# A change to a kernel

A Trainium2 kernel in raw Bass. Each change is traced through the code before it is run; then its result is given, and at the end why.

## The inputs

The reference program's inputs, by name, type and shape:

~~~text
x: float32 [4, 512, 512]
fside_BxSx1_0: float32 [4, 512, 1]
cond_2048: float32 [4, 512]
L1_cond_W_emb: float32 [512, 1024]
L1_cond_b_emb: float32 [1024]
L1_cond_g_norm: float32 [512]
L1_cond_W_qkv: float32 [512, 1536]
L1_cond_g_q: float32 [32]
L1_cond_g_k: float32 [32]
L1_cond_W_out: float32 [512, 512]
L2_cond_W_ih: float32 [512, 1536]
L2_cond_W_hh: float32 [512, 1536]
L2_cond_b_ih: float32 [1536]
L2_cond_b_hh: float32 [1536]
~~~

## The kernel

This version passes the check below. Parts that the changes do not touch are left out, as marked.

~~~python
from contextlib import ExitStack
import concourse.bass as bass
from concourse import mybir
from concourse.alu_op_type import AluOpType as ALU
FP32 = mybir.dt.float32
FP16 = mybir.dt.float16
INT32 = mybir.dt.int32
INT16 = mybir.dt.int16
UINT16 = mybir.dt.uint16
ACT = mybir.ActivationFunctionType
AX = mybir.AxisListType
P = 128
B, S, D = 4, 512, 512
NT = S // P
NC = D // P
TOPK = 5120
HEADS = 16
DH = D // HEADS
HPG = P // DH
QK = 2 * HEADS
GATES = 3
EPS = 1e-6
LOWEST = -3.0e38
N_VALUES = S * D
PER = NT * D
HIGH_BITS, LOW_BITS = 15, 16
FIRST_HIGH = B
FIRST_ABOVE = FIRST_HIGH + B * HIGH_BITS
FIRST_LOW = FIRST_ABOVE + B
COUNTS = FIRST_LOW + B * LOW_BITS
UNITS = [(g, t, pair) for g in range(NC) for t in range(NT) for pair in range(2)]
AHEAD = 2
TURNS = 2 * NT
STEPS_PER_CHUNK = 32
CHUNKS = S // STEPS_PER_CHUNK
FAR = 2.0 ** 24
COPIES = 5
SEMAPHORES = """
x_in0 x_in1 x_in2 x_in3 side_in small_in w_hh_in w_emb_in w_qkv_in w_out_in w_ih_in grid_in out0 out1 out2 out3
const weighted exp_rows diagonal keys_act keys_dve
prepared sums absmax w_high w_low
mask_made mask_summed sum_copied counted ranked bound based highs lows
pivot zeros gt_sign equal quota places prefix taken masked
row_power row_root row_rms diagonals x_turned normed_turned x_cols x_normed
projected qk_square qk_rows head_power values head_root qk_normed keys_gained
stack_high stack_low stack_turned heads_act heads_dve
scores neg_top exp probs_turned probs_act probs_dve pv inv_weight inv_spread inv_spread_act inv_turned inv_cols out_cols
w_out plus_o plus_w_out x_most ih_most ih_scale ih_parts
gru_ready gru_first gates_in_sum gates_in x_scale x_high x_low rows_sum rows_out grid sampling x3
r_productsA z_productsA n_productsA r_productsB z_productsB n_productsB
rsumA zsumA nlineA rsigA zsigA tanhA keepA zhA highA lineA lowA stateA putA
rsumB zsumB nlineB rsigB zsigB tanhB keepB zhB highB lineB lowB stateB putB
last_rows last_taken_act last_taken_dve
""".split()
def sampling_job(j):
    b, r = divmod(j, 24)
    return (b, r, None) if r < 12 else (b, 12 + (r - 12) % 3, (r - 12) // 3)
def count_kind(n):
    if n < FIRST_HIGH:
        return "sign", 0, n
    if n < FIRST_ABOVE:
        return ("high", *divmod(n - FIRST_HIGH, B))
    if n < FIRST_LOW:
        return "above", 0, n - FIRST_ABOVE
    return ("low", *divmod(n - FIRST_LOW, B))
def bounds_before(n):
    return min(max(n, FIRST_HIGH), FIRST_ABOVE) - FIRST_HIGH + max(n - FIRST_LOW, 0)
def has_base(n):
    kind, i, _ = count_kind(n)
    return kind == "high" and i < HIGH_BITS - 1 or kind == "low" and i < LOW_BITS - 1
def bases_before(n):
    return sum(has_base(m) for m in range(n))
def grid_count(b, r, k):
    return 20 * b + (r + 1 if r < 12 else 12 + 2 * k + r - 11)
def side_groups(q):
    made = [("gates", q + 1, j) for j in range(12)] if q + 1 < CHUNKS else []
    rows = [("rows", i) for i in range(4 * q - 16, 4 * q - 12) if i >= 0]
    out = []
    for i in range(4):
        out += made[3 * i:3 * i + 3] + rows[i:i + 1]
    return out
def side_table():
    table, number = {}, 12
    for q in range(CHUNKS):
        s = q * STEPS_PER_CHUNK
        for group in side_groups(q):
            table[s] = (group, 0, number % 2)
            table[s + 1] = (group, 1, number % 2)
            s += 2
            number += 1
    return table
SIDE = side_table()
BANK_USE = [("gates", 0, j) for j in range(12)] + [SIDE[s][0] for s in sorted(SIDE) if SIDE[s][1] == 0]
def add_table():
    queue, table = [], {}
    for s in range(S):
        if (s + 1) % P == 0:
            queue += [(s // P, b, k) for b in range(B) for k in range(NC)]
        if queue and s + 1 < S:
            table[s] = queue.pop(0)
    return table
ADDS = add_table()
def side_taken(s, bank_use):
    kind, *args = BANK_USE[bank_use]
    return ("gates_in", 12 * args[0] + args[1] + 1) if kind == "gates" else ("rows_out", args[0] + 1)
class Kernel:
    def __init__(self, nc, ctx, args):
        self.nc, self.ctx = nc, ctx
        (self.d_x, self.d_fside, self.d_cond, self.d_w_emb, self.d_b_emb, self.d_g_norm, self.d_w_qkv, self.d_g_q, self.d_g_k,
         self.d_w_out, self.d_w_ih, self.d_w_hh, self.d_b_ih, self.d_b_hh, self.d_out) = args
        self.sem = {n: ctx.enter_context(nc.semaphore(n)) for n in SEMAPHORES}
        self.psum = ctx.enter_context(nc.psum_tensor("psum", [P, 8, 512], FP32))
        self.banks = [self.psum[:, i] for i in range(8)]
        kib = {"rows": 32, "cols": 32, "work": 32.25, "cond": 8, "w_a": 24, "w_out": 8, "w_b": 24,
               "w_hh": 24, "scratch": 16}
        self.regions = {n: ctx.enter_context(nc.sbuf_tensor(f"region_{n}", [P, int(k * 256)], FP32))
                        for n, k in kib.items()}
        self.layout()
    def view(self, region, at_kib, dtype, *shape):
        n = 1
        for s in shape:
            n *= s
        words = n * {FP32: 4, INT32: 4, FP16: 2, INT16: 2, UINT16: 2}[dtype] // 4
        flat = self.regions[region][:, int(at_kib * 256):int(at_kib * 256) + words]
        if dtype is not FP32:
            flat = flat.bitcast(dtype)
        names = " ".join(f"d{i}" for i in range(len(shape)))
        sizes = {f"d{i}": s for i, s in enumerate(shape[1:], 1)}
        return flat.rearrange(f"p ({names}) -> p {names}", **sizes) if len(shape) > 1 else flat
    def small(self, name, *shape, dtype=FP32):
        return self.ctx.enter_context(self.nc.sbuf_tensor(name, [P, *shape], dtype))
    def bank(self, i, *shape, at=0):
        n = 1
        for s in shape:
            n *= s
        names = " ".join(f"d{j}" for j in range(len(shape)))
        sizes = {f"d{j}": s for j, s in enumerate(shape[1:], 1)}
        flat = self.banks[i][:, at:at + n]
        return flat.rearrange(f"p ({names}) -> p {names}", **sizes) if len(shape) > 1 else flat
    def layout(self):
        view, small = self.view, self.small
# ... lines 142 to 146 left out
        self.half = small("half", 1)
        self.minus_half = small("minus_half", 1)
        self.before = small("before", P)
        self.feature = small("feature", NC)
        self.x = view("rows", 0, FP32, B, NT, D)
        self.cond_rows = view("cond", 0, FP32, B, D)
# ... lines 153 to 160 left out
        self.w_hh_raw = [view(region, at, FP32, GATES * D) for region, at in
                         (("scratch", 0), ("scratch", 6), ("cols", 26), ("w_b", 18))]
        self.w_emb = view("cols", 0, FP32, NC, 2 * D)
        self.w_qkv = view("w_a", 0, FP32, NC, GATES * D)
        self.w_out = view("w_out", 0, FP32, NC, D)
# ... lines 166 to 191 left out
        self.uhalves = [f.bitcast(UINT16).rearrange("p (n two) -> p n two", two=2) for f in self.flat]
        self.masks = [view("cols", 4 * b, FP16, PER // P, P) for b in range(B)]
        self.counts = small("counts", B, dtype=FP16)
        self.enough = small("enough", B)
# ... lines 196 to 215 left out
        self.row_eq = small("row_eq", B)
        self.squares = view("cols", 30, FP32, D)
        self.row_power = small("row_power", B, NT)
        self.row_rms = small("row_rms", B, NT)
        self.xT = view("cols", 0, FP32, NC, B, S)
        self.diagonal = view("work", 24, FP32, NT, P)
        self.qk = view("work", 0, FP32, NT, QK, DH)
        self.sq_qk = view("work", 24, FP32, QK, DH)
        self.stacks_of = [[view("work", 28, FP16, HEADS, 4, DH), view(*place, FP16, HEADS, 4, DH)]
                          for place in (("cond", 0), ("rows", 0), ("rows", 8), ("rows", 16))]
        self.probs = [view("rows", 8 * b, FP32, 4, S) for b in range(B)]
        self.probT = view("work", 0, FP32, HPG, NT, S)
# ... lines 228 to 241 left out
        self.ih = [small(f"ih_{x}", 1) for x in ("absmax", "power", "scale", "unscale")]
        self.place = view("cond", 0, FP32, B, D)
        self.whole = view("w_b", 0, FP32, B, D)
        self.as_int = view("w_b", 8, INT32, B, D)
        self.w0 = view("w_b", 8, FP32, B, D)
        self.right = view("w_b", 16, FP32, B, D)
        self.sampling = view("rows", 0, FP32, B, NC, D)
        self.part = view("scratch", 12, FP32, 2, D)
        self.state = view("work", 0, FP32, S + 1, NC, B)
        self.gates_in = view("scratch", 0, FP32, 2, 2 * GATES * 2, B, STEPS_PER_CHUNK)
        self.bias_in = small("bias_in", 2, GATES, 2)
        self.parts = [[small(f"parts{parity}{half}", 2, B, 2, dtype=FP16) for half in "AB"] for parity in range(2)]
        self.rz = [small(f"rz{h}", 2, 2, B) for h in "AB"]
        self.z = [small(f"z{h}", 2, B) for h in "AB"]
# ... lines 256 to 267 left out
    def slots(self, i):
        return self.bank(i, COPIES, 2, B, 4)
R_BANK, Z_BANK, N_BANK, SIDE_BANK = (0, 3), (1, 4), (2, 5), (6, 7)
def sp_program(e, k):
# ... lines 272 to 295 left out
    e.wait_ge(s["pv"], 2 * NC * B)
    e.dma_start(k.place.rearrange("p b d -> p (b d)"),
                k.d_cond.rearrange("b d -> (b d)").partition_broadcast(P)).then_inc(s["grid_in"], 16)
    for group in range(3 * B):
        tile, b = divmod(group, B)
        slot = group % 4
        e.wait_ge(s["rows_out"], 4 * (group + 1))
# ... lines 303 to 309 left out
def pool_program(e, k):
# ... lines 311 to 322 left out
    e.affine_select(out=k.before[:], in_=k.ones[:], compare_op=ALU.is_gt, fill=0.0, base=0, pattern=[[1, P]],
                    channel_multiplier=-1).then_inc(s["const"], 1)
    e.iota(k.feature[:], [[P, NC]], base=0, channel_multiplier=1, allow_small_or_imprecise_dtypes=True).then_inc(s["const"], 1)
    for b in range(B):
        for t in range(NT):
# ... lines 328 to 357 left out
    for c in range(NC):
        for g in range(GATES):
            cols = slice(g * D, (g + 1) * D)
            w, n = k.w_ih[:, c, cols], 3 * (GATES * c + g)
            e.tensor_tensor(w, w, k.ih[2][:].broadcast_to([P, D]), ALU.mult).then_inc(s["ih_parts"], 1)
            e.wait_ge(s["ih_parts"], n + 1)
            e.tensor_copy(k.w_ih16[:, 0, c, cols], w).then_inc(s["ih_parts"], 1)
            e.wait_ge(s["ih_parts"], n + 2)
            e.tensor_tensor(k.w_ih16[:, 1, c, cols], w, k.w_ih16[:, 0, c, cols], ALU.subtract).then_inc(s["ih_parts"], 1)
    pool_out_adds(e, k, B - 1)
    pool_gru(e, k)
def pool_keys(e, k, b, t):
    s = k.sem
    n = NT * b + t
    e.wait_ge(s["qk_normed"], n + 1)
    if n == 0:
        e.wait_ge(s["prepared"], 22)
    e.tensor_tensor(k.qk[:, t, HEADS:], k.qk[:, t, HEADS:], k.gain[:].unsqueeze(1).broadcast_to([P, HEADS, DH]),
                    ALU.mult).then_inc(s["keys_gained"], 1)
def pool_out_adds(e, k, b):
    s = k.sem
    e.wait_ge(s["out_cols"], NC * (b + 1))
    e.wait_ge(s["x_cols"], NC * (b + 1))
    for m in range(NC):
        e.tensor_tensor(k.xT[:, m, b], k.xT[:, m, b], k.oT[:, m], ALU.add).then_inc(s["plus_o"], 1)
def pool_gru(e, k):
    s = k.sem
    for half in range(2):
        e.memset(k.mix[half][:], 1.0).then_inc(s["gru_ready"], 1)
        e.memset(k.keep[half][:], 0.0).then_inc(s["gru_ready"], 1)
    e.wait_ge(s["gru_ready"], 4)
    for half in range(2):
        e.memset(k.mix[half][:, :, :, 0], 0.0).then_inc(s["gru_ready"], 1)
    e.wait_ge(s["x_most"], NC * B + 1)
    e.partition_all_reduce(k.xs[0][:], k.x_most_all[:], P, bass.bass_isa.ReduceOp.max).then_inc(s["absmax"], 1)
    for st in range(S):
        pool_zh(e, k, st, 0)
        pool_zh(e, k, st, 1)
        pool_state(e, k, st, 0)
        pool_state(e, k, st, 1)
        if st < 96:
            b, r, c = sampling_job(st)
            if r == 14:
                to = k.sampling[:, b, c]
                n = 2 * (NC * b + c)
                e.wait_ge(s["grid"], grid_count(b, 13, c))
                e.tensor_tensor(to, to, k.part[:, c % 2], ALU.add).then_inc(s["sampling"], 1)
                e.wait_ge(s["sampling"], n + 1)
                e.tensor_tensor(to[:, c * P:(c + 1) * P], to[:, c * P:(c + 1) * P], k.ident[:], ALU.add).then_inc(s["sampling"], 1)
def pool_zh(e, k, st, half):
    s = k.sem
    h = "AB"[half]
    e.wait_ge(s[f"zsig{h}"], st + 1)
    if st:
        e.wait_ge(s[f"line{h}"], st)
    e.tensor_tensor(k.add[half][:, :, :, 1], k.z[half][:], k.line[half][:, :, :, 1], ALU.mult).then_inc(s[f"zh{h}"], 1)
def pool_state(e, k, st, half):
    s = k.sem
    h = "AB"[half]
    e.wait_ge(s[f"line{h}"], st + 1)
    e.tensor_copy(k.state[:, st + 1, 2 * half:2 * half + 2], k.line[half][:, :, :, 1]).then_inc(s[f"state{h}"], 1)
def act_program(e, k):
    s = k.sem
    e.dma_start(k.cond_rows.rearrange("p b d -> p (b d)"),
                k.d_cond.rearrange("b d -> (b d)").partition_broadcast(P)).then_inc(s["side_in"], 16)
    for b in range(B):
        e.dma_start(k.fside[:, b], k.d_fside[b].rearrange("(t p) o -> p (t o)", p=P),
                    allow_slow_non_contiguous=True).then_inc(s["side_in"], 16)
    for b in range(B):
        e.wait_ge(s["weighted"], 7 * b + 1)
        for t in range(NT):
            e.activation(k.v[:, b, t], k.x[:, b, t], ACT.Exp, bias=k.neg_max[:, b, t:t + 1],
                         accum_out=k.total[:, b, t:t + 1]).then_inc(s["exp_rows"], 1)
        if b:
            act_keys(e, k, b - 1, NT)
    act_keys(e, k, B - 1, NT // 2)
    act_search(e, k)
    e.wait_ge(s["pivot"], 4)
    e.wait_ge(s["w_low"], NC * GATES)
    for b in range(B):
# ... lines 438 to 449 left out
def act_keys(e, k, b, tiles):
    s = k.sem
    e.wait_ge(s["diagonal"], 4 * b + tiles)
    e.activation(k.keys[:, b, :tiles * D], k.halves[b][:, :tiles * D, 1], ACT.Copy).then_inc(s["keys_act"], 1)
def act_search(e, k):
    s = k.sem
    for n in range(COUNTS):
        act_copy_sum(e, k, n)
        if n and has_base(n - 1):
            act_base(e, k, n - 1)
        i, odd = divmod(n - 2 * FIRST_HIGH, 2)
        if odd == 0 and 0 <= i < NC * GATES:
            act_high_weights(e, k, *divmod(i, GATES))
def act_copy_sum(e, k, n):
    s = k.sem
    b = n % B
    e.wait_ge(s["mask_summed"], n + 1)
    e.activation(k.counts[:, b:b + 1], k.bank(b, 2)[:, 0:1], ACT.Copy).then_inc(s["sum_copied"], 1)
def act_base(e, k, n):
    s = k.sem
    b = n % B
    e.wait_ge(s["bound"], bounds_before(n) + 1)
    e.activation(k.base[:, b:b + 1], k.bound[:, b:b + 1], ACT.Identity, scale=k.two[:], bias=k.minus_half[:]).then_inc(s["based"], 1)
def weight_blocks(k, c, g):
    raw = k.w_hh_raw[c][:, g * D:(g + 1) * D].rearrange("p (m c n) -> p m c n", m=2, c=2)
    high, low = (k.w16[:, part, c].rearrange("p (m g c) n -> p m g c n", m=2, g=GATES)[:, :, g] for part in range(2))
    return raw, high, low
def act_high_weights(e, k, c, g):
    s = k.sem
    raw, high, _ = weight_blocks(k, c, g)
    e.wait_ge(s["prepared"], 13)
    e.activation(high, raw, ACT.Copy, scale=k.w_scale[:]).then_inc(s["w_high"], 1)
def act_row_scales(e, k, b):
    s = k.sem
    for t in range(NT):
        n = NT * b + t
        e.wait_ge(s["masked"], n + 1)
        if n:
            e.wait_ge(s["row_power"], n)
        e.activation(k.squares, k.x[:, b, t], ACT.Square, accum_out=k.row_power[:, b, t:t + 1]).then_inc(s["row_power"], 1)
    e.wait_ge(s["row_rms"], 2 * b + 1)
    e.activation(k.row_rms[:, b], k.row_rms[:, b], ACT.Sqrt).then_inc(s["row_root"], 1)
def act_columns(e, k, b):
    s = k.sem
    if b == 0:
        e.wait_ge(s["prepared"], 25)
    else:
        e.wait_ge(s["pv"], 2 * NC * b)
    for c in range(NC):
        e.wait_ge(s["normed_turned"], NC * b + c + 1)
        e.activation(k.xnT[:, c], k.bank(2 + c % 2, S), ACT.Identity, scale=k.col_scale[:, c, b:b + 1],
                     bias=k.col_shift[:, c, b:b + 1]).then_inc(s["x_normed"], 1)
def act_take_projected(e, k, b, t):
    s = k.sem
    n = NT * b + t
    if n:
        e.wait_ge(s["head_power"], 3 * n - 2)
    for i in range(2):
        bank = 3 * (t % 2) + i
        e.wait_ge(s["projected"], 3 * n + i + 1)
        e.activation(k.sq_qk[:, i * HEADS:(i + 1) * HEADS], k.bank(bank, HEADS, DH), ACT.Square).then_inc(s["qk_square"], 1)
        e.activation(k.qk[:, t, i * HEADS:(i + 1) * HEADS], k.bank(bank, HEADS, DH), ACT.Copy).then_inc(s["qk_rows"], 1)
    e.wait_ge(s["head_power"], 3 * n + 2)
    e.activation(k.head_power[:, t], k.head_power[:, t], ACT.Sqrt).then_inc(s["head_root"], 1)
def act_stack(e, k, b, t, i):
    s = k.sem
    n = NT * b + t
    stack = k.stacks_of[b][i]
    src = k.qk[:, t, i * HEADS:(i + 1) * HEADS].unsqueeze(2).broadcast_to([P, HEADS, 2, DH])
    hi = stack[:, :, 0:2] if i == 0 else stack[:, :, 0:4:2]
    e.wait_ge(s[("qk_normed", "keys_gained")[i]], n + 1)
    if n:
        e.wait_ge(s["stack_turned"], 2 * (2 * (n - 1) + i) + 2)
    e.activation(hi, src, ACT.Copy).then_inc(s["stack_high"], 1)
def act_turn_stack(e, k, b, t, i):
    s = k.sem
    to = k.banks[6][:].bitcast(FP16).rearrange("p (h n) -> p h n", h=8)
    e.wait_ge(s["stack_turned"], 2 * (TURNS * b + 2 * t + i) + 1)
    if t == i == 0:
        e.wait_ge(s["x_cols"], NC * (b + 1))
    e.activation((k.qT, k.kT)[i][:, 0:8, t * P:(t + 1) * P], to, ACT.Copy).then_inc(s["heads_act"], 1)
# ... lines 531 to 544 left out
def act_divide(e, k, b, g):
    s = k.sem
    e.wait_ge(s["inv_turned"], NC * b + g + 1)
    e.activation(k.oT[:, g], k.bank(7, S), ACT.Copy).then_inc(s["inv_cols"], 1)
# ... lines 549 to 589 left out
def act_register(e, name, source):
    r = e.alloc_register(name)
    e.reg_load(r, source[0:1, 0:1].bitcast(INT32))
    return r
def act_put(e, k, st, half):
    s = k.sem
    h = "AB"[half]
    q, ss = divmod(st, STEPS_PER_CHUNK)
    if ss == 0 and half == 0:
        e.wait_ge(s["gates_in"], 12 * (q + 1))
    if st:
        e.wait_ge(s[f"nline{h}"], st)
    to = k.psum[:, 3 * half:3 * half + 3, :8 * B].rearrange("p g (c b q) -> p g c b q", c=2, b=B)[:, :, :, :, 3]
    given = k.gates_in[:, q % 2, 6 * half:6 * half + 6, :, ss].rearrange("p (g c) b -> p g c b", g=GATES)
    e.activation(to, given, ACT.Copy).then_inc(s[f"put{h}"], 1)
def act_split_inputs(e, k, q, c, x_scale):
    s = k.sem
    source = k.xT[:, c, :, q * STEPS_PER_CHUNK:(q + 1) * STEPS_PER_CHUNK]
    high = k.x_parts[:, q % 2, 0, c].rearrange("p (b s) -> p b s", b=B)
    if q > 2 and c == 0:
        e.wait_ge(s["gates_in_sum"], 12 * (q - 1))
    e.activation(high, source, ACT.Copy, scale=x_scale).then_inc(s["x_high"], 1)
def act_take_gates(e, k, q, j, bank, scale):
    s = k.sem
    m, g, ch = j // 6, j % 6 // 2, j % 2
    e.wait_ge(s["gates_in_sum"], 12 * q + j + 1)
    if q >= 2 and j == 0:
        for h in "AB":
            e.wait_ge(s[f"put{h}"], STEPS_PER_CHUNK * (q - 1))
    e.activation(k.gates_in[:, q % 2, j], k.bank(bank, B, STEPS_PER_CHUNK), ACT.Identity, scale=scale,
                 bias=k.bias_in[:, m, g, ch:ch + 1]).then_inc(s["gates_in"], 1)
def act_take_rows(e, k, i, bank):
    s = k.sem
    group, quarter = divmod(i, 4)
    slot = group % 4
    e.wait_ge(s["rows_sum"], i + 1)
    if group >= 4 and quarter == 0:
        e.wait_ge(s[f"out{slot}"], 16 * (group // 4))
    if i == 0:
        e.wait_ge(s["sampling"], 2 * NC * B)
    e.activation(k.rows_out[:, slot, quarter * P:(quarter + 1) * P], k.bank(bank, P), ACT.Copy).then_inc(s["rows_out"], 1)
def act_gru(e, k):
# ... lines 632 to 635 left out
    for j in range(12):
        act_take_gates(e, k, 0, j, SIDE_BANK[j % 2], first_scale)
    e.wait_ge(s["x_scale"], 7)
    x_scale = act_register(e, "act_x_scale", k.xs[2])
# ... lines 640 to 644 left out
    for half in range(2):
        act_put(e, k, 0, half)
    for st in range(S):
        q, ss = divmod(st, STEPS_PER_CHUNK)
        act_sigmoid_r(e, k, st, 0, unscale)
        act_sigmoid_z(e, k, st, 0, unscale)
# ... lines 651 to 656 left out
        if st + 1 < S:
            act_put(e, k, st + 1, 1)
        if st in SIDE and SIDE[st][1] == 1:
            (kind, *args), _, parity = SIDE[st]
            if kind == "gates":
                act_take_gates(e, k, *args, SIDE_BANK[parity], gates_scale)
            else:
                act_take_rows(e, k, *args, SIDE_BANK[parity])
        if 26 <= ss < 26 + NC and q + 2 < CHUNKS:
            act_split_inputs(e, k, q + 2, ss - 26, x_scale)
def act_sigmoid_r(e, k, st, half, unscale):
    s = k.sem
    h = "AB"[half]
    e.wait_ge(s[f"rsum{h}"], st + 1)
    e.activation(k.mix[half][:, :, :, 3], k.rz[half][:, 0], ACT.Sigmoid, scale=unscale).then_inc(s[f"rsig{h}"], 1)
def act_sigmoid_z(e, k, st, half, unscale):
    s = k.sem
    h = "AB"[half]
    e.wait_ge(s[f"zsum{h}"], st + 1)
    e.activation(k.z[half][:], k.rz[half][:, 1], ACT.Sigmoid, scale=unscale).then_inc(s[f"zsig{h}"], 1)
def act_tanh(e, k, st, half, unscale):
    s = k.sem
    h = "AB"[half]
    e.wait_ge(s[f"nline{h}"], st + 1)
    e.activation(k.add[half][:, :, :, 0], k.nline[half][:, :, :, 3], ACT.Tanh, scale=unscale).then_inc(s[f"tanh{h}"], 1)
# ... lines 682 to 752 left out
def dve_search(e, k):
# ... lines 754 to 760 left out
    for n in range(FIRST_HIGH, COUNTS):
        if n >= FIRST_HIGH + 3:
            dve_take_count(e, k, n - 3)
        dve_mask(e, k, n)
        i, odd = divmod(n - 2 * FIRST_HIGH - 3, 2)
        if odd == 0 and 0 <= i < NC * GATES:
            dve_low_weights(e, k, *divmod(i, GATES))
    for n in range(COUNTS - 3, COUNTS):
        dve_take_count(e, k, n)
    bounds = B * (HIGH_BITS + LOW_BITS)
    whole = k.pivot[:].bitcast(INT16).rearrange("p (n two) -> p n two", two=2)
    uwhole = k.pivot[:].bitcast(UINT16).rearrange("p (n two) -> p n two", two=2)
    e.wait_ge(s["bound"], bounds)
    e.tensor_scalar(k.low[:], k.bound[:], -0.5, None, ALU.add).then_inc(s["pivot"], 1)
    e.tensor_copy(whole[:, :, 1], k.high[:]).then_inc(s["pivot"], 1)
    e.wait_ge(s["pivot"], 1)
    e.tensor_copy(uwhole[:, :, 0], k.low[:]).then_inc(s["pivot"], 1)
# ... lines 778 to 795 left out
def dve_mask(e, k, n):
    s = k.sem
    kind, i, b = count_kind(n)
    col = slice(b, b + 1)
    mask = k.masks[b].rearrange("p c m -> p (c m)")
    if kind == "high":
        if i:
            e.wait_ge(s["bound"], bounds_before(n - B) + 1)
        e.tensor_scalar(mask, k.keys[:, b], 2.0 ** -(HIGH_BITS - i), k.bound[:, col], ALU.mult, ALU.is_ge).then_inc(s["mask_made"], 1)
    elif kind == "above":
        e.wait_ge(s["bound"], bounds_before(n - B) + 1)
        e.tensor_scalar(k.above[:, col], k.bound[:, col], 0.5, None, ALU.add).then_inc(s["highs"], 1)
# ... lines 808 to 811 left out
        e.scalar_tensor_tensor(k.lows[:, b], k.keys[:, b], k.high[:, col], k.uhalves[b][:, :, 0],
                               ALU.is_equal, ALU.mult).then_inc(s["lows"], 1)
    elif i == 0:
        e.wait_ge(s["lows"], b + 1)
# ... lines 816 to 820 left out
def dve_take_count(e, k, n):
    s = k.sem
    kind, i, b = count_kind(n)
    col = slice(b, b + 1)
    count = k.bank(b, 4)[:, 2:3]
    e.wait_ge(s["counted"], n + 1)
    if kind == "above":
        e.tensor_tensor(k.low_rank[:, col], k.rank[:, col], count, ALU.subtract).then_inc(s["ranked"], 1)
        return
    if i:
        e.wait_ge(s["based"], bases_before(n - B) + 1)
    if kind == "low" and i == 0:
        e.wait_ge(s["ranked"], 8 + b)
    wanted = k.rank if kind == "high" else k.low_rank
    base = k.half[:] if kind == "low" and i == 0 else k.base[:, col]
    e.scalar_tensor_tensor(k.bound[:, col], count, wanted[:, col], base, ALU.is_ge, ALU.add).then_inc(s["bound"], 1)
def dve_low_weights(e, k, c, g):
    s = k.sem
    raw, high, low = weight_blocks(k, c, g)
    e.wait_ge(s["w_high"], GATES * c + g + 1)
    e.scalar_tensor_tensor(low, raw, k.w_scale[:], high, ALU.mult, ALU.subtract).then_inc(s["w_low"], 1)
def dve_finish_mask(e, k, b):
# ... lines 843 to 847 left out
    for t in range(NT):
        e.tensor_scalar(k.eq[:, t], k.side[:, b, t], 0.0, 0.0, ALU.is_equal, ALU.add,
                        accum_out=k.n_eq[:, b, t:t + 1]).then_inc(s["equal"], 1)
    e.wait_ge(s["equal"], 4 * (b + 1))
# ... lines 852 to 876 left out
def dve_row_scales(e, k, b):
    s = k.sem
    e.wait_ge(s["row_power"], NT * (b + 1))
    e.tensor_scalar(k.row_rms[:, b], k.row_power[:, b], 1.0 / D, EPS, ALU.mult, ALU.add).then_inc(s["row_rms"], 1)
    e.wait_ge(s["row_root"], b + 1)
    e.reciprocal(k.row_rms[:, b], k.row_rms[:, b]).then_inc(s["row_rms"], 1)
# ... lines 883 to 910 left out
def dve_norm_heads(e, k, b, t):
    s = k.sem
    n = NT * b + t
    e.wait_ge(s["head_power"], 3 * n + 3)
    e.wait_ge(s["qk_rows"], 2 * n + 2)
    e.tensor_tensor(k.qk[:, t], k.qk[:, t], k.head_power[:, t].unsqueeze(2).broadcast_to([P, QK, DH]),
                    ALU.mult).then_inc(s["qk_normed"], 1)
def dve_stack(e, k, b, t, i):
    s = k.sem
    n = NT * b + t
    stack = k.stacks_of[b][i]
    hi = stack[:, :, 0:2] if i == 0 else stack[:, :, 0:4:2]
    lo = stack[:, :, 2:4] if i == 0 else stack[:, :, 1:4:2]
    e.wait_ge(s["stack_high"], 2 * n + i + 1)
    if i:
        e.wait_ge(s["keys_gained"], n + 1)
    for slot in range(2):
        e.tensor_tensor(lo[:, :, slot], k.qk[:, t, i * HEADS:(i + 1) * HEADS], hi[:, :, slot],
                        ALU.subtract).then_inc(s["stack_low"], 1)
def dve_turn_stack(e, k, b, t, i):
    s = k.sem
    to = k.banks[7][:].bitcast(FP16).rearrange("p (h n) -> p h n", h=8)
    e.wait_ge(s["stack_turned"], 2 * (TURNS * b + 2 * t + i) + 2)
    e.tensor_copy((k.qT, k.kT)[i][:, 8:16, t * P:(t + 1) * P], to).then_inc(s["heads_dve"], 1)
def dve_out_adds(e, k, b):
    s = k.sem
    for m in range(NC):
        n = NC * b + m
        e.wait_ge(s["w_out"], n + 1)
        e.wait_ge(s["plus_o"], n + 1)
        e.tensor_tensor(k.xT[:, m, b], k.xT[:, m, b], k.bank(m, S), ALU.add).then_inc(s["plus_w_out"], 1)
        e.wait_ge(s["plus_w_out"], n + 1)
        e.tensor_reduce(k.x_most[:, n:n + 1], k.xT[:, m, b], AX.X, ALU.max, apply_absolute_value=True).then_inc(s["x_most"], 1)
def dve_maxima(e, k, b, n):
    s = k.sem
    g, t, pair = UNITS[n]
    col = t * HEADS + g * HPG + 2 * pair
    u = len(UNITS) * b + n
    if n == 0 and b:
        e.wait_ge(s["exp"], 2 * u)
    for i in range(2):
        e.wait_ge(s["scores"], 2 * u + i + 1)
        e.tensor_reduce(k.top[:, col + i:col + i + 1], k.bank(2 * pair + i, S), AX.X, ALU.max).then_inc(s["neg_top"], 1)
    e.wait_ge(s["neg_top"], 3 * u + 2)
    e.tensor_scalar(k.neg_top[:, col:col + 2], k.top[:, col:col + 2], k.minus_logit_scale[:], None, ALU.mult).then_inc(s["neg_top"], 1)
def dve_divide(e, k, b, g):
    s = k.sem
    n = NC * b + g
    e.wait_ge(s["pv"], 2 * n + 2)
    e.wait_ge(s["inv_cols"], n + 1)
    e.tensor_tensor(k.oT[:, g], k.bank(6, S), k.oT[:, g], ALU.mult).then_inc(s["out_cols"], 1)
def dve_weight_job(e, k, job):
    s = k.sem
    if job < NC:
        if job == 0:
            e.wait_ge(s["w_ih_in"], 16)
        e.tensor_reduce(k.ih_chunk_most[:, job:job + 1], k.w_ih[:, job], AX.X, ALU.max, apply_absolute_value=True).then_inc(s["ih_most"], 1)
    elif job == NC:
        e.wait_ge(s["ih_most"], NC)
        e.tensor_reduce(k.ih_chunk_most[:, NC:], k.ih_chunk_most[:, :NC], AX.X, ALU.max).then_inc(s["ih_most"], 1)
        dve_scale_of(e, k, k.ih, "ih_scale", 2)
def dve_scale_of(e, k, tiles, name, reduced):
    s = k.sem
    absmax, power, scale, unscale = tiles
    e.wait_ge(s["absmax"], reduced)
    e.tensor_scalar(absmax[:], absmax[:], 2.0 ** -60, None, ALU.max).then_inc(s[name], 1)
    e.wait_ge(s[name], 1)
    e.tensor_scalar(power[:].bitcast(INT32), absmax[:].bitcast(INT32), 0x7F800000, None, ALU.bitwise_and).then_inc(s[name], 1)
    e.wait_ge(s[name], 2)
    e.reciprocal(scale[:], power[:]).then_inc(s[name], 1)
    e.tensor_scalar(unscale[:], power[:], 2.0 ** -13, None, ALU.mult).then_inc(s[name], 1)
    e.wait_ge(s[name], 3)
    e.tensor_scalar(scale[:], scale[:], 2.0 ** 13, None, ALU.mult).then_inc(s[name], 1)
# ... lines 984 to 1009 left out
    for n, (g, t, pair) in enumerate(UNITS):
        u = len(UNITS) * b + n
        if n + AHEAD < len(UNITS):
            dve_maxima(e, k, b, n + AHEAD)
        if n > 4 and n % 8 == 3:
            dve_divide(e, k, b, g - 1)
        e.wait_ge(s["probs_turned"], 2 * u + 2)
        if n % 8 == 0 and n:
            e.wait_ge(s["pv"], 2 * (NC * b + g - 1) + 1)
        if n % 8 == 4 and n > 4:
            e.wait_ge(s["pv"], 2 * (NC * b + g))
        e.tensor_copy(k.probT[:, 2 * pair + 1, :, t * P:(t + 1) * P], k.bank(5, NT, P)).then_inc(s["probs_dve"], 1)
        if n % 8 == 7:
            e.wait_ge(s["exp"], 2 * u + 2)
            spread = NC * b + g
            if spread:
                if spread <= NC * (B - 1):
                    e.wait_ge(s["inv_spread"], spread)
                else:
                    e.wait_ge(s["inv_spread_act"], spread - NC * (B - 1))
            e.reciprocal(k.inv_weight[:], k.weight[:, :, g * HPG:(g + 1) * HPG]).then_inc(s["inv_weight"], 1)
        if b == B - 1 and n >= 6:
            dve_weight_job(e, k, n - 6)
    dve_divide(e, k, b, NC - 1)
    if b + 1 < B:
        dve_columns(e, k, b + 1)
    else:
        dve_out_adds(e, k, b)
def dve_split_inputs(e, k, q, c):
    s = k.sem
    source = k.xT[:, c, :, q * STEPS_PER_CHUNK:(q + 1) * STEPS_PER_CHUNK]
    high, low = (k.x_parts[:, q % 2, part, c].rearrange("p (b s) -> p b s", b=B) for part in range(2))
    e.wait_ge(s["x_high"], NC * (q - 1) + c + 1)
    e.scalar_tensor_tensor(low, source, k.xs[2][:], high, ALU.mult, ALU.subtract).then_inc(s["x_low"], 1)
def dve_sampling_job(e, k, job):
    s = k.sem
    b, r, c = sampling_job(job)
    n = grid_count(b, r, c)
    place, fl, integer, left, nxt = k.place[:, b], k.whole[:, b], k.as_int[:, b], k.w0[:, b], k.right[:, b]
    if r == 14:
        return
    if job == 0:
        e.wait_ge(s["grid_in"], 16)
    else:
        e.wait_ge(s["grid"], n - 1)
    if r == 0:
        e.tensor_scalar(place, place, 1.0, 0.5, ALU.add, ALU.mult).then_inc(s["grid"], 1)
    elif r == 1:
        e.tensor_scalar(place, place, float(D - 1), FAR, ALU.mult, ALU.min).then_inc(s["grid"], 1)
    elif r == 2:
        e.tensor_scalar(place, place, -FAR, None, ALU.max).then_inc(s["grid"], 1)
    elif r == 3:
        e.tensor_copy(integer, place).then_inc(s["grid"], 1)
    elif r == 4:
        e.tensor_copy(fl, integer).then_inc(s["grid"], 1)
    elif r == 5:
        e.tensor_tensor(nxt, fl, place, ALU.is_gt).then_inc(s["grid"], 1)
    elif r == 6:
        e.tensor_tensor(fl, fl, nxt, ALU.subtract).then_inc(s["grid"], 1)
    elif r == 7:
        e.tensor_tensor(place, place, fl, ALU.subtract).then_inc(s["grid"], 1)
    elif r == 8:
        e.tensor_scalar(left, place, -1.0, 1.0, ALU.mult, ALU.add).then_inc(s["grid"], 1)
    elif r == 9:
        e.tensor_scalar(nxt, fl, 1.0, 0.0, ALU.add, ALU.max).then_inc(s["grid"], 1)
    elif r == 10:
        e.tensor_scalar(nxt, nxt, float(D - 1), None, ALU.min).then_inc(s["grid"], 1)
    elif r == 11:
        e.tensor_scalar(fl, fl, 0.0, float(D - 1), ALU.max, ALU.min).then_inc(s["grid"], 1)
    elif r == 12:
        e.wait_ge(s["gates_in_sum"], 12)
        e.scalar_tensor_tensor(k.sampling[:, b, c], fl, k.feature[:, c:c + 1], left, ALU.is_equal, ALU.mult).then_inc(s["grid"], 1)
    else:
        before = NC * b + c - 2
        if before >= 0:
            e.wait_ge(s["sampling"], 2 * before + 1)
        e.scalar_tensor_tensor(k.part[:, c % 2], nxt, k.feature[:, c:c + 1], place, ALU.is_equal, ALU.mult).then_inc(s["grid"], 1)
def dve_add_states(e, k, tile, b, c):
    s = k.sem
    rows = slice(tile * P, (tile + 1) * P)
    if b == c == 0:
        for h in "AB":
            e.wait_ge(s[f"state{h}"], (tile + 1) * P)
    e.scalar_tensor_tensor(k.xT[:, c, b, rows], k.state[:, 1 + tile * P:1 + (tile + 1) * P, c, b], k.h_unscale[:],
                           k.xT[:, c, b, rows], ALU.mult, ALU.add).then_inc(s["x3"], 1)
def dve_gru(e, k):
    s = k.sem
    done = s["gru_first"]
    e.tensor_copy(k.both[:], k.b_ih[:]).then_inc(done, 1)
    e.wait_ge(done, 1)
    e.tensor_tensor(k.both[:, :2], k.b_ih[:, :2], k.b_hh[:, :2], ALU.add).then_inc(done, 1)
    e.wait_ge(done, 2)
    e.tensor_scalar(k.bias_in[:].rearrange("p m g c -> p g m c"), k.both[:].rearrange("p g (m c) -> p g m c", c=2),
                    k.gate_scale[:], None, ALU.mult).then_inc(done, 1)
    e.wait_ge(s["probs_act"], len(UNITS) * B)
    e.wait_ge(s["w_out"], NC * B)
    e.wait_ge(s["pv"], 2 * NC * B)
    for bank in R_BANK + Z_BANK:
        e.memset(k.slots(bank)[:, 0, :, :, 2], 0.0).then_inc(done, 1)
    for half in range(2):
        e.tensor_scalar(k.slots(N_BANK[half])[:, 0, :, :, 2], k.b_hh[:, 2, 2 * half:2 * half + 2].unsqueeze(2).broadcast_to([P, 2, B]),
                        k.gate_scale[:], None, ALU.mult).then_inc(done, 1)
    e.tensor_scalar(k.state[:, 0], k.condT[:].rearrange("p b k -> p k b"), k.h_scale[:], None, ALU.mult).then_inc(done, 1)
    e.wait_ge(done, 10)
    e.wait_ge(s["gru_ready"], 6)
    for half in range(2):
        first = k.state[:, 0, 2 * half:2 * half + 2]
        e.tensor_copy(k.parts[0][half][:, :, :, 1], first).then_inc(done, 1)
        e.tensor_copy(k.line[half][:, :, :, 1], first).then_inc(done, 1)
        e.wait_ge(done, 11 + 3 * half)
        e.tensor_tensor(k.parts[0][half][:, :, :, 0], first, k.parts[0][half][:, :, :, 1], ALU.subtract).then_inc(done, 1)
    e.wait_ge(s["ih_scale"], 5)
    e.tensor_tensor(k.first_scale[:], k.gate_scale[:], k.ih[3][:], ALU.mult).then_inc(done, 1)
    e.wait_ge(s["x_most"], NC * B)
    e.tensor_reduce(k.x_most_all[:], k.x_most[:], AX.X, ALU.max).then_inc(s["x_most"], 1)
    dve_scale_of(e, k, k.xs, "x_scale", 3)
    e.wait_ge(s["x_scale"], 5)
    e.tensor_tensor(k.gates_scale[:], k.xs[3][:], k.ih[3][:], ALU.mult).then_inc(s["x_scale"], 1)
    e.wait_ge(s["x_scale"], 6)
    e.tensor_scalar(k.gates_scale[:], k.gates_scale[:], k.gate_scale[:], None, ALU.mult).then_inc(s["x_scale"], 1)
    for c in range(NC):
        dve_split_inputs(e, k, 1, c)
    for st in range(S):
        q, ss = divmod(st, STEPS_PER_CHUNK)
        nxt = (st + 1) % 2
        dve_r_sum(e, k, st, 0)
        dve_z_sum(e, k, st, 0)
        dve_n_line(e, k, st, 0)
        dve_r_sum(e, k, st, 1)
        dve_keep(e, k, st, 0)
        dve_high(e, k, st, 0, nxt)
        dve_line(e, k, st, 0)
        dve_z_sum(e, k, st, 1)
        dve_low(e, k, st, 0, nxt)
        dve_n_line(e, k, st, 1)
        dve_keep(e, k, st, 1)
        dve_high(e, k, st, 1, nxt)
        dve_line(e, k, st, 1)
        dve_low(e, k, st, 1, nxt)
        if 26 <= ss < 26 + NC and q + 2 < CHUNKS:
            dve_split_inputs(e, k, q + 2, ss - 26)
        if st < 96:
            dve_sampling_job(e, k, st)
        if st in ADDS:
            dve_add_states(e, k, *ADDS[st])
    for b in range(B):
        for c in range(NC):
            dve_add_states(e, k, NT - 1, b, c)
def dve_r_sum(e, k, st, half):
    s = k.sem
    h = "AB"[half]
    e.wait_ge(s[f"r_products{h}"], st + 1)
    e.tensor_reduce(k.rz[half][:, 0], k.slots(R_BANK[half])[:, 0], AX.X, ALU.add).then_inc(s[f"rsum{h}"], 1)
def dve_z_sum(e, k, st, half):
    s = k.sem
    h = "AB"[half]
    e.wait_ge(s[f"z_products{h}"], st + 1)
    e.tensor_reduce(k.rz[half][:, 1], k.slots(Z_BANK[half])[:, 0], AX.X, ALU.add).then_inc(s[f"zsum{h}"], 1)
def dve_n_line(e, k, st, half):
    s = k.sem
    h = "AB"[half]
    e.wait_ge(s[("rsigA", "n_productsB")[half]], st + 1)
    e.wait_ge(s[("n_productsA", "rsigB")[half]], st + 1)
    e.tensor_tensor_scan(k.nline[half][:].rearrange("p c b q -> p (c b q)"), k.mix[half][:].rearrange("p c b q -> p (c b q)"),
                         k.bank(N_BANK[half], 8 * B), 0.0, ALU.mult, ALU.add).then_inc(s[f"nline{h}"], 1)
def dve_keep(e, k, st, half):
    s = k.sem
    h = "AB"[half]
    e.wait_ge(s[f"zsig{h}"], st + 1)
    e.tensor_scalar(k.keep[half][:, :, :, 1], k.z[half][:], 1.0, k.minus_h_scale[:], ALU.subtract, ALU.mult).then_inc(s[f"keep{h}"], 1)
def dve_high(e, k, st, half, nxt):
    s = k.sem
    h = "AB"[half]
    e.wait_ge(s[f"tanh{h}"], st + 1)
    e.wait_ge(s[f"keep{h}"], st + 1)
    e.wait_ge(s[f"zh{h}"], st + 1)
    e.tensor_tensor_scan(k.parts[nxt][half][:].rearrange("p c b q -> p (c b q)"), k.keep[half][:].rearrange("p c b q -> p (c b q)"),
                         k.add[half][:].rearrange("p c b q -> p (c b q)"), 0.0, ALU.mult, ALU.add).then_inc(s[f"high{h}"], 1)
def dve_line(e, k, st, half):
    s = k.sem
    h = "AB"[half]
    e.tensor_tensor_scan(k.line[half][:].rearrange("p c b q -> p (c b q)"), k.keep[half][:].rearrange("p c b q -> p (c b q)"),
                         k.add[half][:].rearrange("p c b q -> p (c b q)"), 0.0, ALU.mult, ALU.add).then_inc(s[f"line{h}"], 1)
def dve_low(e, k, st, half, nxt):
    s = k.sem
    h = "AB"[half]
    e.wait_ge(s[f"line{h}"], st + 1)
    e.wait_ge(s[f"high{h}"], st + 1)
    e.tensor_tensor(k.parts[nxt][half][:, :, :, 0], k.line[half][:, :, :, 1], k.parts[nxt][half][:, :, :, 1],
                    ALU.subtract).then_inc(s[f"low{h}"], 1)
def pe_program(e, k):
# ... lines 1201 to 1216 left out
    tile = NT - 1
    rows = slice(tile * P, (tile + 1) * P)
    for b in range(B):
        e.wait_ge(s["x3"], NC * (B * tile + b + 1))
        for c in range(NC):
            made = e.matmul(k.bank(b, D), k.xT[:, c, b, rows], k.sampling[:, b, c], start=(c == 0), stop=(c == NC - 1))
        made.then_inc(s["last_rows"], 1)
def pe_count(e, k, n):
    s = k.sem
    b = n % B
    e.wait_ge(s["mask_made"], n + 1)
    for c in range(PER // P):
        made = e.matmul(k.bank(b, 2), k.masks[b][:, c], k.ones16[:, 0:2], start=(c == 0), stop=(c == PER // P - 1))
    made.then_inc(s["mask_summed"], 1)
    e.wait_ge(s["sum_copied"], n + 1)
    e.matmul(k.bank(b, 4)[:, 2:3], k.ones16[:], k.counts[:, b:b + 1], start=True, stop=True).then_inc(s["counted"], 1)
def pe_places(e, k, b):
    s = k.sem
    places = k.bank(6, B, NT)
    e.wait_ge(s["equal"], 4 * (b + 1))
    if b:
        e.wait_ge(s["quota"], 7 * b + 1)
    e.matmul(places[:, b], k.before[:], k.n_eq[:, b], start=True, stop=False)
    e.wait_ge(s["quota"], 7 * b + 7)
    e.matmul(places[:, b], k.ones[:], k.earlier[:, b], start=False, stop=True).then_inc(s["places"], 1)
# ... lines 1242 to 1287 left out
    for half in range(2):
# ... lines 1289 to 1296 left out
def pe_out_matmuls(e, k, b):
    s = k.sem
    e.wait_ge(s["out_cols"], NC * (b + 1))
    if b == 0:
        e.wait_ge(s["w_out_in"], 16)
    for m in range(NC):
        if b < B - 1:
            n = NT * (b + 1)
            if m < 2:
                e.wait_ge(s["qk_rows"], 2 * (n + 2) + m + 1)
            elif m == 2:
                e.wait_ge(s["values"], n + 3)
            else:
                e.wait_ge(s["qk_rows"], 2 * (n + 3) + 1)
        elif m == 0:
            e.wait_ge(s["exp"], 2 * len(UNITS) * B)
        for c in range(NC):
            made = e.matmul(k.bank(m, S), k.w_out[:, c, m * P:(m + 1) * P], k.oT[:, c], start=(c == 0), stop=(c == NC - 1))
        made.then_inc(s["w_out"], 1)
# ... lines 1316 to 1347 left out
def pe_weighted_values(e, k, b, g, half, kt):
    s = k.sem
    u = len(UNITS) * b + 8 * g + 4 * half + 4
    queries = slice(half * 2 * P, (half + 1) * 2 * P)
    if kt == 0:
        e.wait_ge(s["probs_act"], u)
# ... lines 1354 to 1379 left out
def pe_attention(e, k, b):
    pe_project(e, k, b, 0, (0, 1, 2))
    if b == 0:
        for later in range(1, B):
            pe_places(e, k, later)
    for t in range(1, NT):
        pe_project(e, k, b, t, (0,))
        if t > 1:
            pe_turn_stack(e, k, b, t - 2, 1)
        pe_project(e, k, b, t, (1, 2))
        pe_turn_stack(e, k, b, t - 1, 0)
    if b:
        pe_out_matmuls(e, k, b - 1)
    pe_turn_stack(e, k, b, NT - 2, 1)
    pe_turn_stack(e, k, b, NT - 1, 0)
    pe_turn_stack(e, k, b, NT - 1, 1)
    for n in range(AHEAD):
        pe_scores(e, k, b, n)
    for n, (g, t, pair) in enumerate(UNITS):
        if n + AHEAD < len(UNITS):
            pe_scores(e, k, b, n + AHEAD)
        if n >= 4:
            group, kt = divmod(n - 4, 4)
            pe_weighted_values(e, k, b, group // 2, group % 2, kt)
            if group % 2 == 1 and kt == NT - 1:
                pe_divide(e, k, b, group // 2)
        pe_turn(e, k, b, n)
    for kt in range(NT):
        pe_weighted_values(e, k, b, NC - 1, 1, kt)
    pe_divide(e, k, b, NC - 1)
    if b + 1 < B:
        pe_columns(e, k, b + 1)
    else:
        pe_out_matmuls(e, k, b)
GRU_UNITS = "AAr AAz AAn ABr BAr BAz BAn BBr ABz BBz ABn BBn".split()
def pe_gate_group(e, k, q, j, ks, bank, number):
    s = k.sem
    m, g, ch = j // 6, j % 6 // 2, j % 2
    block = g * NC + 2 * m + ch
    cols = slice(block * P, (block + 1) * P)
    if ks[0] == 0:
        pe_side_bank(e, k, number)
        if q == 0 and j == 0:
            e.wait_ge(s["ih_parts"], 3 * NC * GATES)
            e.wait_ge(s["plus_w_out"], NC * B)
        if q and j == 0:
            e.wait_ge(s["x_low"], NC * q)
    for c in ks:
        if q == 0:
            made = e.matmul(k.bank(bank, P), k.w_ih[:, c, cols], k.xT[:, c, :, :STEPS_PER_CHUNK], start=(c == 0), stop=(c == NC - 1))
        else:
            for part in range(4):
                made = e.matmul(k.bank(bank, P), k.w_ih16[:, part // 2, c, cols], k.x_parts[:, q % 2, part % 2, c],
                                start=(c == part == 0), stop=(c == part == NC - 1))
    if ks[-1] == NC - 1:
        made.then_inc(s["gates_in_sum"], 1)
def pe_side_bank(e, k, number):
    s = k.sem
    if number >= 2:
        name, value = side_taken(s, number - 2)
        e.wait_ge(s[name], value)
    elif number == 0:
        e.wait_ge(s["out_cols"], NC * B)
    else:
        e.wait_ge(s["inv_cols"], NC * B)
def pe_rows_group(e, k, i, ks, bank, number):
    s = k.sem
    group, quarter = divmod(i, 4)
    tile, b = divmod(group, B)
    cols = slice(quarter * P, (quarter + 1) * P)
    if ks[0] == 0:
        pe_side_bank(e, k, number)
        e.wait_ge(s["x3"], NC * (B * tile + b + 1))
        e.wait_ge(s["sampling"], 2 * NC * (b + 1))
    for c in ks:
        made = e.matmul(k.bank(bank, P), k.xT[:, c, b, tile * P:(tile + 1) * P], k.sampling[:, b, c, cols],
                        start=(c == 0), stop=(c == NC - 1))
    if ks[-1] == NC - 1:
        made.then_inc(s["rows_sum"], 1)
def pe_gru(e, k):
    s = k.sem
    for j in range(12):
        pe_gate_group(e, k, 0, j, range(NC), SIDE_BANK[j % 2], j)
    at = {u: i for i, u in enumerate(GRU_UNITS)}
    final_unit = {(h, g): max((r + h + g for r in "AB"), key=at.get) for h in "AB" for g in "rzn"}
    number = 11
    for st in range(S):
        now = st % 2
        started, ready = set(), set()
        for u in GRU_UNITS:
            read, h, g = "AB".index(u[0]), u[1], u[2]
            half = "AB".index(h)
            bank = {"r": R_BANK, "z": Z_BANK, "n": N_BANK}[g][half]
            if read not in ready:
                ready.add(read)
                if st == 0:
                    e.wait_ge(s["gru_first"], 16)
                    e.wait_ge(s["w_low"], NC * GATES)
                else:
                    e.wait_ge(s[f"low{u[0]}"], st)
            first = (h, g) not in started
            if first:
                started.add((h, g))
                if g == "r":
                    e.wait_ge(s[f"put{h}"], st + 1)
                if st:
                    e.wait_ge(s[{"r": f"rsum{h}", "z": f"zsum{h}", "n": f"nline{h}"}[g]], st)
                elif g == "n":
                    e.wait_ge(s["gru_first"], 9)
            for ch in range(2):
                for c in range(2):
                    for part in range(2):
                        made = e.matmul(k.slots(bank)[:, :, ch, :, 0:2], k.w16[:, part, 2 * read + c, 6 * half + 2 * "rzn".index(g) + ch],
                                        k.parts[now][read][:, c].unsqueeze(1).broadcast_to([P, COPIES, B, 2]),
                                        start=first and ch == c == part == 0, stop=(read == 1), skip_group_check=True)
            if final_unit[h, g] == u:
                made.then_inc(s[f"{g}_products{h}"], 1)
        if st in SIDE:
            (kind, *args), part, parity = SIDE[st]
            number += part == 0
            ks = (0, 1) if part == 0 else (2, 3)
            if kind == "gates":
                pe_gate_group(e, k, *args, ks, SIDE_BANK[parity], number)
            else:
                pe_rows_group(e, k, *args, ks, SIDE_BANK[parity], number)
def build(nc, *args):
    with ExitStack() as ctx:
        k = Kernel(nc, ctx, args)
        with nc.Block() as block:
            block.tensor(lambda e: pe_program(e, k))
            block.vector(lambda e: dve_program(e, k))
            block.scalar(lambda e: act_program(e, k))
            block.gpsimd(lambda e: pool_program(e, k))
            block.sync(lambda e: sp_program(e, k))
_INS = ["x", "fside_BxSx1_0", "cond_2048", "L1_cond_W_emb", "L1_cond_b_emb", "L1_cond_g_norm", "L1_cond_W_qkv", "L1_cond_g_q",
        "L1_cond_g_k", "L1_cond_W_out", "L2_cond_W_ih", "L2_cond_W_hh", "L2_cond_b_ih", "L2_cond_b_hh"]
def kernel(**inputs):
    import numpy as _np
    import concourse.bacc as _bacc
    from concourse import mybir as _mybir
    from concourse.bass_utils import run_bass_kernel_spmd as _run
    nc = _bacc.Bacc("TRN2", target_bir_lowering=False, num_devices=1)
    arrays, args = {}, []
    for name in _INS:
        a = _np.ascontiguousarray(inputs[name])
        arrays[f"in_{name}_dram"] = a
        args.append(nc.dram_tensor(f"in_{name}_dram", a.shape, _mybir.dt.from_np(a.dtype), kind="ExternalInput").ap())
    out = nc.dram_tensor("out_dram", (B, S, D), FP32, kind="ExternalOutput").ap()
    build(nc, *args, out)
    r = _run(nc, [arrays], core_ids=[0])
    return r.results[0]["out_dram"]
~~~

## The check

Each version is built for the chip and then run in the instruction-level simulator with its race detector on. The run must end, and the outputs must be finite and agree with the reference within bounds. A version can fail by a data race, a semaphore race, a deadlock, NaN or inf, wrong values, a read of memory that it has not written, or a refusal by the build. The simulator fills memory that was never written with NaN and refuses most reads of bytes that still belong to an earlier tile.

## Change 1, to the kernel above

~~~diff
--- before.py
+++ after.py
@@ -71,7 +71,7 @@
 def bases_before(n):
     return sum(has_base(m) for m in range(n))
 def grid_count(b, r, k):
-    return 20 * b + (r + 1 if r < 12 else 12 + 2 * k + r - 11)
+    return 2 * (20 * b + (r + 1 if r < 12 else 12 + 2 * k + r - 11))
 def side_groups(q):
     made = [("gates", q + 1, j) for j in range(12)] if q + 1 < CHUNKS else []
     rows = [("rows", i) for i in range(4 * q - 16, 4 * q - 12) if i >= 0]
@@ -395,8 +395,8 @@
         pool_zh(e, k, st, 1)
         pool_state(e, k, st, 0)
         pool_state(e, k, st, 1)
-        if st < 96:
-            b, r, c = sampling_job(st)
+        if st < 192 and st % 2 == 0:
+            b, r, c = sampling_job(st // 2)
             if r == 14:
                 to = k.sampling[:, b, c]
                 n = 2 * (NC * b + c)
@@ -1041,14 +1041,15 @@
     high, low = (k.x_parts[:, q % 2, part, c].rearrange("p (b s) -> p b s", b=B) for part in range(2))
     e.wait_ge(s["x_high"], NC * (q - 1) + c + 1)
     e.scalar_tensor_tensor(low, source, k.xs[2][:], high, ALU.mult, ALU.subtract).then_inc(s["x_low"], 1)
-def dve_sampling_job(e, k, job):
+def dve_sampling_job(e, k, job, half):
     s = k.sem
     b, r, c = sampling_job(job)
-    n = grid_count(b, r, c)
-    place, fl, integer, left, nxt = k.place[:, b], k.whole[:, b], k.as_int[:, b], k.w0[:, b], k.right[:, b]
+    n = grid_count(b, r, c) - 1 + half
+    cols = slice(half * D // 2, (half + 1) * D // 2)
+    place, fl, integer, left, nxt = (t[:, b, cols] for t in (k.place, k.whole, k.as_int, k.w0, k.right))
     if r == 14:
         return
-    if job == 0:
+    if n == 1:
         e.wait_ge(s["grid_in"], 16)
     else:
         e.wait_ge(s["grid"], n - 1)
@@ -1078,12 +1079,12 @@
         e.tensor_scalar(fl, fl, 0.0, float(D - 1), ALU.max, ALU.min).then_inc(s["grid"], 1)
     elif r == 12:
         e.wait_ge(s["gates_in_sum"], 12)
-        e.scalar_tensor_tensor(k.sampling[:, b, c], fl, k.feature[:, c:c + 1], left, ALU.is_equal, ALU.mult).then_inc(s["grid"], 1)
+        e.scalar_tensor_tensor(k.sampling[:, b, c, cols], fl, k.feature[:, c:c + 1], left, ALU.is_equal, ALU.mult).then_inc(s["grid"], 1)
     else:
         before = NC * b + c - 2
         if before >= 0:
             e.wait_ge(s["sampling"], 2 * before + 1)
-        e.scalar_tensor_tensor(k.part[:, c % 2], nxt, k.feature[:, c:c + 1], place, ALU.is_equal, ALU.mult).then_inc(s["grid"], 1)
+        e.scalar_tensor_tensor(k.part[:, c % 2, cols], nxt, k.feature[:, c:c + 1], place, ALU.is_equal, ALU.mult).then_inc(s["grid"], 1)
 def dve_add_states(e, k, tile, b, c):
     s = k.sem
     rows = slice(tile * P, (tile + 1) * P)
@@ -1135,8 +1136,8 @@
         dve_r_sum(e, k, st, 0)
         dve_z_sum(e, k, st, 0)
         dve_n_line(e, k, st, 0)
+        dve_keep(e, k, st, 0)
         dve_r_sum(e, k, st, 1)
-        dve_keep(e, k, st, 0)
         dve_high(e, k, st, 0, nxt)
         dve_line(e, k, st, 0)
         dve_z_sum(e, k, st, 1)
@@ -1148,8 +1149,8 @@
         dve_low(e, k, st, 1, nxt)
         if 26 <= ss < 26 + NC and q + 2 < CHUNKS:
             dve_split_inputs(e, k, q + 2, ss - 26)
-        if st < 96:
-            dve_sampling_job(e, k, st)
+        if st < 192:
+            dve_sampling_job(e, k, *divmod(st, 2))
         if st in ADDS:
             dve_add_states(e, k, *ADDS[st])
     for b in range(B):
@@ -1412,6 +1413,7 @@
     else:
         pe_out_matmuls(e, k, b)
 GRU_UNITS = "AAr AAz AAn ABr BAr BAz BAn BBr ABz BBz ABn BBn".split()
+SIDE_AFTER = ("ABr", "BBn")
 def pe_gate_group(e, k, q, j, ks, bank, number):
     s = k.sem
     m, g, ch = j // 6, j % 6 // 2, j % 2
@@ -1494,14 +1496,14 @@
                                         start=first and ch == c == part == 0, stop=(read == 1), skip_group_check=True)
             if final_unit[h, g] == u:
                 made.then_inc(s[f"{g}_products{h}"], 1)
-        if st in SIDE:
-            (kind, *args), part, parity = SIDE[st]
-            number += part == 0
-            ks = (0, 1) if part == 0 else (2, 3)
-            if kind == "gates":
-                pe_gate_group(e, k, *args, ks, SIDE_BANK[parity], number)
-            else:
-                pe_rows_group(e, k, *args, ks, SIDE_BANK[parity], number)
+            if st in SIDE and u in SIDE_AFTER:
+                (kind, *args), part, parity = SIDE[st]
+                c = 2 * part + SIDE_AFTER.index(u)
+                number += c == 0
+                if kind == "gates":
+                    pe_gate_group(e, k, *args, (c,), SIDE_BANK[parity], number)
+                else:
+                    pe_rows_group(e, k, *args, (c,), SIDE_BANK[parity], number)
 def build(nc, *args):
     with ExitStack() as ctx:
         k = Kernel(nc, ctx, args)
~~~

### Trace

1. Diff in order.
 - `grid_count` returns twice its old value, which changes the targets on semaphore `grid`.
 - `pool_gru` runs job `st // 2` on even `st` below 192, where it ran job `st` below 96. It touches `sampling` and `part`.
 - `dve_sampling_job` takes a `half`; `place`, `whole`, `as_int`, `w0`, `right`, `sampling` and `part` are cut to 256 columns.
 - `dve_gru` puts `dve_keep(A)` before `dve_r_sum(B)`.
 - `dve_gru` calls the job with `*divmod(st, 2)` while `st < 192`.
 - `pe_gru` issues side matmuls one `c` at a time, after units `ABr` and `BBn`, into banks 6 and 7.

2. Numbering on `grid`. `n = grid_count(b, r, c) - 1 + half`. Job 0 gives 1 and 2; r=11 at b=0 gives 23 and 24; r=12, c=0 gives 25 and 26; r=13, c=0 gives 27 and 28; r=13, c=3 gives 39 and 40. At b=1, r=0 gives 41 and 42. Each executed call increments once, the r=14 calls return first, and every call but n=1 waits for `n - 1`. The sequence has no gap, ending at 160. The chain stays fully serial.

3. Halves as data. All the rules r=0 to r=13 are elementwise along D, and `cols` is 0:256 or 256:512. `k.feature[:, c:c + 1]` is a per-partition scalar and is not cut. Is an odd half read before its `grid_in` data? Half 1 of job 0 waits for `grid` 1, which follows the wait for `grid_in` 16 on the same queue. Closed.

4. Pool addition. It waits for `grid_count(b, 13, c)`, for b=0, c=0 that is 28, so both halves of r=13 are done, and both halves of r=12 before them (26). Rewriting `part[:, c % 2]` waits for `sampling` at `2 * before + 1`, the increment of the Pool addition that read that slot. For c=2, b=0, that is 1. Both halves take this wait. Closed.

5. `dve_keep(A)` moved up. It waits for `zsigA` at `st + 1`. The scalar engine begins each step with `act_sigmoid_r(A)` and `act_sigmoid_z(A)`, needing `rsumA` and `zsumA`, which the vector queue issues before `dve_n_line(A)`. No need of `rsumB` stands between in the printed lines. The old readers of `keep[0]` are the scans of the previous step, and `dve_low(A)` waited for `lineA` and `highA` there. Closed.

6. PE interleaving. At part 0, `c` is 0 after `ABr` and 1 after `BBn`; at part 1 it is 2 and 3. So `ks[0] == 0` and `ks[-1] == NC - 1` each hold once per group, and `number` rises once. Could the open recurrent accumulation be disturbed by `start` in a side bank? `R_BANK`, `Z_BANK` and `N_BANK` are banks 0 to 5 and the side banks 6 and 7; the Trainium skill's PSUM page says a first matmul clears bits only in its own 2 KiB bank. Closed. The side-bank wait before `c == 0` asks for use `number - 2`, taken by the scalar engine at step s - 3 or earlier, before PE's step s can begin. `x_low` for gates chunk q+1 is finished in chunk q-1 at ss=29. Closed too.

7. Timing of the sampling matrices. Job 23 (b=0, c=3, r=14) was at step 23 and is now at 46; job 47 at 94; job 71 at 142; job 95 at 190. Who waits on `sampling`?
 - `pe_rows_group` waits for `2 * NC * (b + 1)`. Rows i=0 lies in chunk 4: `side_groups(4)` is three gates groups and then rows 0, so it takes steps 134 and 135 (128 + 6). It needs 8, reached in Pool's step 46.
 - For b=1, chunk 5, steps 166 on, it needs 16, reached at 94. For b=2, 198 on, it needs 24, reached at 142. For b=3, 230 on, it needs 32, reached at 190. These are all in time.
 - `act_take_rows` has another: `if i == 0: e.wait_ge(s["sampling"], 2 * NC * B)`, which is 32, all four batches.

8. When is that last wait met? `act_gru` calls `act_take_rows` where `SIDE[st][1] == 1`, so for rows 0 at st=135, inside the scalar engine's own loop. Value 32 is made by job 95: `n = 2 * (NC * 3 + 3) = 30`, and the two additions raise `sampling` to 31 and 32. Pool issues them at st=190, after `pool_zh` and `pool_state` of step 190.

9. Can Pool get to step 190 while the scalar engine stands at step 135? `pool_zh` waits for `zsig{h}` at `st + 1`. For step 136 that is 137, incremented only by `act_sigmoid_z` at step 136. The scalar queue is strict FIFO by the skill's TensorE page, and its `act_take_rows` wait precedes step 136. Pool therefore stops at step 136.

10. Value at that moment. Pool has issued even steps through 134, jobs 0 to 67. Job 67 is b=2, r = 12 + (19 - 12) % 3 = 13, so the last r=14 was job 65: b=2, c=1, `n = 18`, giving `sampling` 20. The wait asks for 32. Pool's step 135 is odd and adds nothing.

11. Could DVE supply what is missing? The increments of `sampling` come only from Pool in printed lines, and DVE's `dve_keep` at step 136 waits for `zsigA` 137 as well, so it stops. PE stops next, on `lowA`. The left-out lines of `act_gru` are inside the scalar queue and cannot run past its own blocked wait. In the old code job 95 was at step 95, forty steps before 135, so the wait was long met; the stretched schedule moves it to 190.

12. Remaining places: new operands are 256-column slices in SBUF on VectorE, legal and with writers under the same names. The layout of `rows_out` is left out, so its overlap with the sampling buffers is undecided and not needed.

13. Forecast: the scalar engine at step 135 waits for `sampling` 32 while Pool, needing the scalar engine's step 136, holds it at 20. This cycle depends only on program order and is certain on every schedule. The other hunks close. The run is expected to hang.

Verdict before the run: it deadlocks (chance of passing: 3 in 100).

### Result

The version deadlocked.

~~~text
DeadlockException: Deadlock detected!
simulate(): machine quiescent with 17 timeline(s) still parked — deadlock:
  core 0 I-101002: parked on SemWait { wait: SyncWait { sync_type: semaphore, id: 194, ant_name: Some("rows_out"), wait_mode: sem_ge_imm, wait_value: Some(4), wait_reg: None }, receive_overhead_ns: 0 }
  core 0 I-21936: parked on SemWait { wait: SyncWait { sync_type: semaphore, id: 214, ant_name: Some("lowA"), wait_mode: sem_ge_imm, wait_value: Some(137), wait_reg: None }, receive_overhead_ns: 12 }
  core 0 I-71841: parked on SemWait { wait: SyncWait { sync_type: semaphore, id: 207, ant_name: Some("rsigA"), wait_mode: sem_ge_imm, wait_value: Some(137), wait_reg: None }, receive_overhead_ns: 11 }
  core 0 I-89012: parked on SemWait { wait: SyncWait { sync_type: semaphore, id: 196, ant_name: Some("sampling"), wait_mode: sem_ge_imm, wait_value: Some(32), wait_reg: None }, receive_overhead_ns: 8 }
[cut]
~~~

## Trying a fix

Steps 7 to 11 found this fault: `sampling` 32 is the wait in `act_take_rows`; `lowA` 137 and `rsigA` 137 are PE and DVE at step 136; `rows_out` 4 is SP. The rest is cut. Rows must start after step 190; the wait likely guards shared bytes, so it stays.

~~~diff
--- before.py
+++ after.py
@@ -75,9 +75,9 @@
 def side_groups(q):
     made = [("gates", q + 1, j) for j in range(12)] if q + 1 < CHUNKS else []
-    rows = [("rows", i) for i in range(4 * q - 16, 4 * q - 12) if i >= 0]
+    rows = [("rows", i) for i in range(4 * q - 24, 4 * q - 20 if q + 1 < CHUNKS else 12 * B) if i >= 0]
     out = []
     for i in range(4):
         out += made[3 * i:3 * i + 3] + rows[i:i + 1]
-    return out
+    return out + rows[4:]
 def side_table():
     table, number = {}, 12
~~~

Rows 0 moves to steps 198 and 199, after the last additions at 190. Chunks 6 to 14 carry 36 rows groups and chunk 15 the other 12, ending at step 503, so all 48 remain in order. PE, the scalar engine and the bank waits share the table. The risk is a left-out line that counts on the old placement, or a race in the split jobs that the deadlock hid; neither shows in printed lines. Chance of passing: 87 in 100.

The patched version passed the check.

The run confirms that the deadlock is gone with the wait for 32 kept; the patched version was not run on a chip. The try misplaces PE: "PE and DVE at step 136" holds for DVE only, since PE waits for `lowA` 137 at step 137. Shared bytes are a guess at left-out layout. The patch cures the fault but leaves chunks 4 and 5 without rows work, which it moves to later chunks. Finishing the sampling jobs before step 135 is another way.

## Why change 1 failed

A queue that stands on a wait performs nothing behind it, so the count must be reachable from what that queue has already given. The rule follows from the in-order scalar queue and the waits of `pool_zh` on it. The first kernel has the same wait for all four batches, but its `if st < 96:` put job 95 at step 95.

A chip would hang too: the code's waits cannot be met, and the skill's hang guide names unsatisfiable semaphore waits as a cause. Not run on a chip.

The trace in hindsight. The forecast was right. Steps 7 and 8 decided it, and steps 9 and 10 closed the cycle; the 20 recounts correctly (jobs 0 to 67, last addition job 65).

Step 11 is false in one detail: "DVE's `dve_keep` at step 136 waits for `zsigA` 137 as well, so it stops". The vector queue stops earlier, in `dve_n_line`, on `rsigA` 137, as the message prints. The cycle is the same.

The failing run confirms the scalar, vector and PE stops; Pool's own wait is not among the printed lines. The patched version passes with all the other hunks of the change in place, which agrees with the trace's closing of them. Neither run shows whether `rows_out` overlaps the sampling buffers, the doubt of step 12, since both keep the wait for 32.

To carry over. When a change spreads background jobs over more loop steps, find every wait on their counts and compare the step where it stands with the new step of the increment that reaches its value, when the producer's own loop depends on the waiting engine.
